# A change to a kernel

A Trainium2 kernel in raw Bass. Each change is traced through the code before it is run; then its result is given, and at the end why.

## The inputs

From the reference program:

~~~python
kernel_name = 'mk_vit_tower_d2_tok_img1024_r4_2649e9'
~~~

The reference program's inputs, by name, type and shape:

~~~text
x: float32 [16, 3, 96, 96]
L0_tok_W: float32 [256, 768]
L0_tok_b: float32 [256]
L0_tok_cls_token: float32 [1, 1, 256]
L0_tok_pos_embed: float32 [1, 37, 256]
L0_attn_w_kv_down: float32 [256, 128]
L0_attn_w_kv_up: float32 [128, 2048]
L0_attn_w_q: float32 [256, 1024]
L0_attn_w_out: float32 [1024, 256]
L0_ffn_gate_w: float32 [8, 256]
L0_ffn_w_gate: float32 [8, 1024, 256]
L0_ffn_w_up: float32 [8, 1024, 256]
L0_ffn_w_down: float32 [8, 256, 1024]
L1_attn_ln1_g: float32 [256]
L1_attn_ln1_b: float32 [256]
L1_attn_Wq: float32 [256, 1024]
L1_attn_Wk: float32 [256, 1024]
L1_attn_Wv: float32 [256, 1024]
L1_attn_Wo: float32 [1024, 256]
L1_attn_ln2_g: float32 [256]
L1_attn_ln2_b: float32 [256]
L1_attn_Wf1: float32 [256, 1024]
L1_attn_Wf2: float32 [1024, 256]
L1_ffn_norm_scale: float32 [256]
L1_ffn_w_router: float32 [8, 256]
L1_ffn_w_up: float32 [8, 1024, 256]
L1_ffn_w_down: float32 [8, 256, 512]
~~~

## The kernel

This version passes the check below. Parts that the changes do not touch are left out, as marked.

~~~python
from contextlib import ExitStack
import concourse.bass as bass
from concourse import mybir
ALU = mybir.AluOpType
ACT = mybir.ActivationFunctionType
AXX = mybir.AxisListType.X
F32 = mybir.dt.float32
U32 = mybir.dt.uint32
P = 128
IMAGES, D, SEQ = 16, 256, 37
TOK = IMAGES * SEQ
KD = D // P
NG, TG = IMAGES // 2, 2 * SEQ
GROUPS = [(TG * g, TG) for g in range(NG)]
TILES = [(t, min(P, TOK - t)) for t in range(0, TOK, P)]
NT = len(TILES)
HALF = TOK // 2
PD = 768
KP = PD // P
HEADS, DH = 16, 64
HD = HEADS * DH
KH = HD // P
RANK = 128
HU = 8
UNITS = NG * HEADS // HU
LAG = 3
NPM = LAG + 1
EXPERTS = 8
PICKS = SEQ // EXPERTS * 2
I0 = 1024
K0 = I0 // P
I1 = 512
# ... lines 33 to 38 stand in the diff
W0 = 2 * KD * I0 + K0 * D
W1 = KD * 2 * I1 + K1 * D
BANK = 512
CONST = {}
# ... lines 43 to 49 stand in the diff
GAIN1, BIAS1, GAIN2, BIAS2, NSCALE = range(5)
def column_pieces(t0, n):
    out = []
    if t0 < BANK:
        w = min(n, BANK - t0)
        out.append((lambda m: m, lambda m: t0, 0, w))
    if t0 + n > BANK:
        a = max(t0, BANK)
        out.append((lambda m: 2, lambda m: a - BANK + m * (TOK - BANK), a - t0, t0 + n - a))
    return out
def vit_tower(nc, patches, tok_w, add_a, add_b, w_q, w_kvd, w_kvu, w_out, gate_w, w_e0,
              l1_wq, l1_wk, l1_wv, l1_wo, l1_wf1, l1_wf2, params, router, w_e1, consts, out):
    with ExitStack() as ctx:
        base = (nc.sbuf_base + 31) // 32 * 32
        end = nc.sbuf_usable_end
        def put(name, shape, offset, dt=F32):
            size = 4
            for n in shape[1:]:
                size *= n
            return nc.alloc_sbuf_tensor_at(name, shape, dt, offset=offset), offset + (size + 31) // 32 * 32
        def sem(name):
            return ctx.enter_context(nc.semaphore(name))
        at = base
        cst, at = put("cst", [P, NCONST], at)
        ones, at = put("ones", [P, P], at)
        neg_half, at = put("neg_half", [P, 1], at)
        par, at = put("par", [P, KD, 5], at)
        gw, at = put("gw", [P, KD, EXPERTS], at)
        rw, at = put("rw", [P, KD, EXPERTS], at)
        stat = []
        for n in range(6):
            s_, at = put(f"stat{n}", [P, 8, 12], at)
            stat.append(s_)
        att_small, at = put("att_small", [P, 2, NPM, 3, HU], at)
        rsm, at = put("rsm", [P, 4, 8 * 8], at)
# ... lines 85 to 91 stand in the diff
        h2, r_ = put("h2", [P, NT, D], rows_at)
        z, r_ = put("z", [P, NT, D], r_)
        nrm, r_ = put("nrm", [P, NT, D], r_)
# ... lines 95 to 101 stand in the diff
        v, at = put("v", [P, NG, HD], at)
        pm, at = put("pm", [P, NPM, HU * TG], at)
        pt, at = put("pt", [P, 2, HU * TG], at)
        B_end = at
        b = B
# ... lines 107 to 111 left out
        xin, b = put("xin", [P, KD, EXPERTS * P], b)
        spread, b = put("spread", [P, EXPERTS, TOK], b)
        hid0, b = put("hid0", [P, 3, K0, P], b)
        sg0, b = put("sg0", [P, 2, BANK], b)
        xe, b = put("xe", [P, D], b)
# ... lines 117 to 126 stand in the diff
        xn1, b = put("xn1", [P, NT, D], b)
# ... lines 128 to 134 stand in the diff
        C = at
        wq0, c_ = put("wq0", [P, KD, HD], C)
        wkvd, c_ = put("wkvd", [P, KD, RANK], c_)
        wkvu, c_ = put("wkvu", [P, 2 * HD], c_)
        wout, c_ = put("wout", [P, KH, D], c_)
        wq1, at = put("wq1", [P, KD, HD], C)
        wk1, at = put("wk1", [P, KD, HD], at)
        wv1, at = put("wv1", [P, KD, HD], at)
        wo1, at = put("wo1", [P, KH, D], at)
        at = max(at, c_)
        E = at
        slot0 = []
        for n in range(2):
            s_, at = put(f"slot0_{n}", [P, W0], at)
            slot0.append(s_)
        slot0.append(put("slot0_2", [P, W0], slot2_at)[0])
        E1 = E + W0 * 4
        assert at <= end, (at, end)
        pat, e_ = put("pat", [P, 2, KP, HALF], E1)
        wtok, e_ = put("wtok", [P, KP, D], e_)
# ... lines 155 to 164 stand in the diff
        addp, _ = put("addp", [P, 2, D], B)
        ps = ctx.enter_context(nc.psum_tensor("ps", [P, 8, BANK], F32))
        def const(name, rows=P):
            a, z_ = CONST[name]
            return cst[0:rows, a:z_]
        ident = const("ident")
        d_const, d_par = sem("d_const"), sem("d_par")
# ... lines 172 to 178 stand in the diff
        class Rows:
            def __init__(self, name):
                self.made, self.added = sem(name + "_made"), sem(name + "_added")
                self.var, self.rstd = sem(name + "_var"), sem(name + "_rstd")
                self.var2, self.rstd2 = sem(name + "_var2"), sem(name + "_rstd2")
                self.normed, self.turned, self.xt = sem(name + "_normed"), sem(name + "_turned"), sem(name + "_xt")
        r_tok, r_out0, r_mid, r_out1, r_ffn = [Rows(n) for n in ("tok", "out0", "mid", "out1", "ffn")]
        class Att:
            def __init__(self, name):
                self.made = sem(name + "_proj")
                self.by_act, self.by_dve = sem(name + "_by_act"), sem(name + "_by_dve")
                self.relu = sem(name + "_relu")
                self.scored, self.masked, self.maxed = sem(name + "_scored"), sem(name + "_masked"), sem(name + "_maxed")
                self.shifted, self.expd, self.summed = sem(name + "_shifted"), sem(name + "_expd"), sem(name + "_summed")
                self.p, self.pt_made, self.pt = sem(name + "_p"), sem(name + "_pt_made"), sem(name + "_pt")
                self.y_made, self.y = sem(name + "_y_made"), sem(name + "_y")
        a0, a1 = Att("a0"), Att("a1")
        logits0, shifted0, exped0 = sem("logits0"), sem("shifted0"), sem("exped0")
        apad_set, affinity_made, d_ready, picks_made, onehot_set = (
            sem("apad_set"), sem("affinity_made"), sem("d_ready"), sem("picks_made"), sem("onehot_set"))
        gathered, xin_act, xin_dve, pick_cols, spread_set = (
            sem("gathered"), sem("xin_act"), sem("xin_dve"), sem("pick_cols"), sem("spread_set"))
        gu0, silu0, hid0_set, down0, xe_set, comb0 = (
# ... lines 202 to 216 stand in the diff
            sp.dma_start(addp[0:TG, 1, :], add_b).then_inc(d_add, 16)
            sp.dma_start(cst[:], consts).then_inc(d_const, 16)
            sp.dma_start(pat[:, 1], patches[1]).then_inc(d_pat[1], 16)
            sp.dma_start(wkvd[:], w_kvd).then_inc(d_qkv, 16)
            sp.dma_start(wq0[:], w_q).then_inc(d_qkv, 16)
            sp.dma_start(wkvu[:], w_kvu).then_inc(d_qkv, 16)
            sp.dma_start(wout[:], w_out).then_inc(d_out0, 16)
            sp.dma_start(gw[:], gate_w).then_inc(d_gw, 16)
# ... lines 225 to 230 stand in the diff
            sp.dma_start(slot0[2][:], w_e0[2]).then_inc(d_e0[2], 16)
            for e in range(3, EXPERTS):
                sp.wait_ge(down0, e - 2)
                sp.dma_start(slot0[e % 3][:], w_e0[e]).then_inc(d_e0[e % 3], 16)
                if e == 4:
                    for dst, src in ((wq1, l1_wq), (wk1, l1_wk), (wv1, l1_wv), (wo1, l1_wo)):
                        sp.dma_start(dst[:], src).then_inc(d_l1, 16)
            sp.wait_ge(down0, EXPERTS)
            sp.dma_start(wf1[:], l1_wf1).then_inc(d_ffn, 16)
# ... lines 240 to 253 stand in the diff
        lat = xt_b
        for c in range(2):
            jobs0.append(([(wkvd[:, k, :], half(xt_a, c)[k]) for k in range(KD)],
                          lat[:, 0, c * HALF:(c + 1) * HALF], "copy"))
        for c in range(2):
            for m in range(KH):
# ... lines 260 to 284 left out
        def _(pe):
            def rows(r, tiles, product, src, step_lag=2):
                n = len(tiles)
                for s in range(n + step_lag):
                    if s < n:
                        if s >= 4:
                            pe.wait_ge(r.added, s - 3)
                        product(s, ps[0:tiles[s][1], s % 4, 0:D]).then_inc(r.made, 1)
# ... lines 293 to 298 left out
            def turn(src, size, bank):
                for k in range(KD):
                    last = nc.tensor.transpose(ps[:, bank, k * P:k * P + size], src[:, k * P:(k + 1) * P],
                                               ident[0:size, 0:size])
                return last
# ... lines 304 to 352 left out
            def product_of(lhs, rhs, blocks, tiles):
                def product(s, dst):
                    t0, size = tiles[s]
# ... lines 356 to 361 left out
            def patch_rows(g, dst):
                c, t0 = divmod(GROUPS[g][0], HALF)
# ... lines 364 to 388 left out
            fresh = [True] * 3
            for g, (t0, size) in enumerate(GROUPS):
                for m in range(KD):
                    for bank, col, off, w in column_pieces(t0, size):
                        bk = bank(m)
                        last = nc.tensor.matmul(ps[:, bk, col(m):col(m) + w], h[0:TG, g, m * P:(m + 1) * P],
                                                ident[0:TG, off:off + w], start=fresh[bk], stop=False,
                                                skip_group_check=True)
# ... lines 397 to 411 left out
            for g in range(NG):
                bank = 4 + g % 4
# ... lines 414 to 468 left out
            def h2_rows(s, dst):
                if s == 0:
                    pe.wait_ge(h2t_set, 3)
                t0, size = TILES[s]
# ... lines 473 to 476 left out
            pe.wait_ge(r_mid.xt, NT)
# ... lines 478 to 484 left out
            pe.wait_ge(r_out1.xt, NT)
            pe.wait_ge(d_ffn, 32)
            for j in range(2 * KF):
                c, m = j // KF, j % KF
                if j >= 8:
                    pe.wait_ge(ffn_act, j - 7)
                for k in range(KD):
                    last = nc.tensor.matmul(ps[:, j % 8, 0:HALF], wf1[:, k, m * P:(m + 1) * P],
                                            xt_a[:, k, c * HALF:(c + 1) * HALF], start=(k == 0), stop=(k == KD - 1))
# ... lines 494 to 505 stand in the diff
                for k in range(KD):
# ... lines 507 to 572 stand in the diff
                for i, (t0, size) in enumerate(tiles):
                    act.wait_ge(r.turned, i + 1)
                    src = ps[:, 4 + i % 2, 0:KD * P].rearrange("p (k n) -> p k n", k=KD)[:, :, 0:size]
                    if gain is None:
                        last = nc.scalar.activation(dst[:, :, t0:t0 + size], src, ACT.Copy)
                    for k in range(KD if gain is not None else 0):
                        if bias is None:
                            last = nc.scalar.activation(dst[:, k, t0:t0 + size], src[:, k, :], ACT.Copy,
                                                        scale=par[:, k, gain:gain + 1])
                        else:
                            last = nc.scalar.activation(dst[:, k, t0:t0 + size], src[:, k, :], ACT.Identity,
                                                        scale=par[:, k, gain:gain + 1],
                                                        bias=par[:, k, bias:bias + 1])
                    last.then_inc(r.xt, 1)
            def attention(a, softmax):
                for s in range(UNITS + LAG + 1):
                    u = s - LAG - 1
                    if u >= 0:
                        g, m0 = u * HU // HEADS, u * HU % HEADS // 2
                        act.wait_ge(a.y_made, u + 1)
                        nc.scalar.activation(
                            qt[:, m0:m0 + HU // 2, g * TG:(g + 1) * TG],
                            ps[:, 6, 0:4 * TG].rearrange("p (m n) -> p m n", m=4), ACT.Copy).then_inc(a.y, 1)
# ... lines 596 to 600 left out
                    if 0 <= u < UNITS:
                        act.wait_ge(a.pt_made, u + 1)
                        if u >= 2:
                            act.wait_ge(a.y_made, u - 1)
                        nc.scalar.activation(
# ... lines 606 to 611 stand in the diff
                nc.scalar.activation(dst, job_result(j, dst), ACT.Copy).then_inc(a0.by_act, 1)
            attention(a0, True)
            turned(r_out0, GROUPS, xt_a)
            act.wait_ge(shifted0, 1)
            nc.scalar.activation(rsm[0:TG, 1, :], rsm[0:TG, 0, :], ACT.Exp).then_inc(exped0, 1)
# ... lines 617 to 625 left out
            for half_ in range(2):
                act.wait_ge(gu0, half_ + 1)
                nc.scalar.activation(sg0[:, half_, :], ps[:, 4 + 2 * half_, :], ACT.Silu).then_inc(silu0, 1)
            with act.Fori(1, EXPERTS) as e:
                for half_ in range(2):
                    act.wait_ge(gu0, 2 * e + half_ + 1)
                    act.wait_ge(hid0_set, 2 * e + half_ - 1)
                    nc.scalar.activation(sg0[:, half_, :], ps[:, 4 + 2 * half_, :], ACT.Silu).then_inc(silu0, 1)
            act.wait_ge(comb0, EXPERTS)
            for n in range(2):
                nc.scalar.activation(xt_a[:, n, 0:BANK], ps[:, n, :], ACT.Copy).then_inc(h2t_set, 1)
            nc.scalar.activation(xt_a[:, :, BANK:TOK],
                                 ps[:, 2, 0:2 * (TOK - BANK)].rearrange("p (m n) -> p m n", m=2),
                                 ACT.Copy).then_inc(h2t_set, 1)
            act.wait_ge(d_par, 32)
            turned(r_mid, TILES, xt_b, GAIN1, BIAS1)
            for j in range(len(jobs1)):
                _, dst, kind = jobs1[j]
                if kind == "phi":
                    act.wait_ge(a1.made, j + 1)
                    if j >= 4:
                        act.wait_ge((a1.by_act, a1.by_dve)[j % 2], (j - 4) // 2 + 1)
                    nc.scalar.activation(phi[:, j % 4, 0, :], job_result(j, dst), ACT.Relu,
                                         scale=-1.0).then_inc(a1.relu, 1)
                    act.wait_ge(a1.relu, j + 1)
                    nc.scalar.activation(phi[:, j % 4, 1, :], phi[:, j % 4, 0, :], ACT.Exp,
                                         scale=-1.0).then_inc(a1.expd, 1)
                elif j % 2 == 0:
                    act.wait_ge(a1.made, j + 1)
                    if j == PHI:
                        act.wait_ge(a1.by_act, j // 2)
                    nc.scalar.activation(dst, job_result(j, dst), ACT.Copy).then_inc(a1.by_act, 1)
            attention(a1, False)
            turned(r_out1, TILES, xt_a, GAIN2, BIAS2)
            for j in range(2 * KF):
                c, m = j // KF, j % KF
                act.wait_ge(ffn_made, j + 1)
# ... lines 663 to 688 stand in the diff
            def link(ins):
                steps[0] += 1
                ins.then_inc(dve_step, 1)
                dve.wait_ge(dve_step, steps[0])
            def moments(src, size, s_, o=0, rms=False):
                link(nc.vector.bn_stats(s_[0:size, 0:6], src))
# ... lines 695 to 702 left out
            def rows(r, tiles, dst, addend, normed, s_):
                n = len(tiles)
                for s in range(n + 1):
                    if s < n:
                        size = tiles[s][1]
                        dve.wait_ge(r.made, s + 1)
                        nc.vector.tensor_tensor(dst[0:size, s, :], ps[0:size, s % 4, 0:D], addend(s, size),
                                                ALU.add).then_inc(r.added, 1)
                        dve.wait_ge(r.added, s + 1)
# ... lines 712 to 716 left out
            def attention(a, softmax):
                mask = const("addmask" if softmax else "mulmask", TG)
                for s in range(UNITS + 1):
                    if s < UNITS:
# ... lines 721 to 726 left out
                        for n in range(2):
                            dst = probs3[:, 4 * n:4 * n + 4, :]
                            src = ps[0:TG, 2 * (s % 2) + n, 0:4 * TG].rearrange("p (h t) -> p h t", h=4)
# ... lines 730 to 745 left out
                    if softmax and s >= 1:
                        b = (s - 1) % NPM
                        dve.wait_ge(a.expd, s)
                        link(nc.vector.tensor_reduce(att_small[0:TG, 0, b, 1, :],
                                                     pm[0:TG, b, :].rearrange("p (h t) -> p h t", h=HU), AXX, ALU.add))
# ... lines 751 to 759 stand in the diff
                nc.vector.tensor_copy(dst, job_result(j, dst)).then_inc(a0.by_dve, 1)
            dve.wait_ge(d_const, 16)
            attention(a0, True)
            rows(r_out0, GROUPS, h, lambda s, n: h[0:n, s, :], x, stat[1])
            link(nc.vector.memset(apad[:], 0.0))
# ... lines 765 to 770 left out
            nc.vector.tensor_tensor(r3[0], lg, small.unsqueeze(2).broadcast_to([TG, NG, EXPERTS]),
                                    ALU.subtract).then_inc(shifted0, 1)
# ... lines 773 to 790 left out
            link(nc.vector.tensor_scalar(loc, idf, const("base_local"), None, ALU.add))
            link(nc.vector.tensor_scalar(glo, idf, const("base_global"), None, ALU.add))
# ... lines 793 to 801 left out
            row = const("row", TG)
# ... lines 803 to 842 left out
            for j, (_, dst, kind) in enumerate(jobs1):
                done = (a1.by_act, a1.by_dve)[j % 2]
# ... lines 845 to 848 left out
                elif j % 2 == 1:
                    dve.wait_ge(a1.made, j + 1)
                    nc.vector.tensor_copy(dst, job_result(j, dst)).then_inc(done, 1)
            attention(a1, False)
            rows(r_out1, TILES, z, lambda s, n: z[0:n, s, :], nrm, stat[4])
            for s in range(NT + 2):
                if s < NT:
                    size = TILES[s][1]
                    dve.wait_ge(r_ffn.made, s + 1)
                    nc.vector.tensor_tensor(z[0:size, s, :], ps[0:size, s % 4, 0:D], z[0:size, s, :],
                                            ALU.add).then_inc(r_ffn.added, 1)
                    dve.wait_ge(r_ffn.added, s + 1)
                    link(nc.vector.tensor_tensor(h2[0:size, s, :], z[0:size, s, :], h2[0:size, s, :], ALU.add))
                    moments(h2[0:size, s, :], size, stat[5][:, s, :]).then_inc(r_ffn.var, 1)
                if 1 <= s <= NT:
                    i, size = s - 1, TILES[s - 1][1]
                    dve.wait_ge(r_ffn.rstd, i + 1)
                    link(normalise(w_rows[0:size, i, :], h2[0:size, i, :], size, stat[5][:, i, :]))
                    nc.vector.tensor_tensor(s_sum[0:size, i, :], w_rows[0:size, i, :], h2[0:size, i, :],
                                            ALU.add).then_inc(s_set, 1)
                    moments(w_rows[0:size, i, :], size, stat[0][:, i, :], rms=True).then_inc(r_ffn.var2, 1)
                if s >= 2:
                    i, size = s - 2, TILES[s - 2][1]
                    dve.wait_ge(r_ffn.rstd2, i + 1)
                    nc.vector.tensor_scalar(xn1[0:size, i, :], w_rows[0:size, i, :], stat[0][0:size, i, 9:10],
                                            None, ALU.mult).then_inc(r_ffn.normed, 1)
            sc = g_rows[:, 1, :]
            link(nc.vector.memset(sc, 0.0))
            dve.wait_ge(logits1, 1)
# ... lines 878 to 881 left out
            sc3 = sc.rearrange("p (i n) -> p i n", i=NT)
            for i in range(NT):
                last = nc.vector.max(tops[:, i, :], sc3[:, i, :])
            link(last)
            for i in range(NT):
                last = nc.vector.max_index(idx_u[:, i, :], tops[:, i, :], sc3[:, i, :])
# ... lines 888 to 929 stand in the diff
            pool.wait_ge(consts_set, 2)
            def roots(var, rstd, tiles, s_):
                for i, (_, size) in enumerate(tiles):
                    root(i, size, var, rstd, s_)
            def root(i, size, var, rstd, s_):
# ... lines 935 to 937 left out
            def attention(a, softmax):
                shape = [TG, HU, TG]
                for s in range(UNITS + 2):
                    if s >= 2:
# ... lines 942 to 944 left out
                        nc.gpsimd.tensor_tensor(p3, p3, att_small[0:TG, 0 if softmax else 1, b, 2, :].unsqueeze(2)
                                                .broadcast_to(shape), ALU.mult).then_inc(a.p, 1)
                    if softmax and s < UNITS:
                        p3 = pm[0:TG, s % NPM, :].rearrange("p (h t) -> p h t", h=HU)
                        pool.wait_ge(a.maxed, s + 1)
                        nc.gpsimd.tensor_tensor(p3, p3, att_small[0:TG, 0, s % NPM, 0, :].unsqueeze(2)
                                                .broadcast_to(shape), ALU.subtract).then_inc(a.shifted, 1)
# ... lines 952 to 955 left out
            for e in range(EXPERTS):
                nc.gpsimd.tensor_scalar(spread[:, e, :], const("tokens"), picks[:, 4, e:e + 1], None,
                                        ALU.is_equal).then_inc(spread_set, 1)
            def two(r, s_a, s_b):
                for s in range(NT + 1):
                    if s < NT:
                        root(s, TILES[s][1], r.var, r.rstd, s_a)
                    if s >= 1:
                        root(s - 1, TILES[s - 1][1], r.var2, r.rstd2, s_b)
            two(r_mid, stat[2], stat[3])
# ... lines 966 to 985 stand in the diff
    p = np.arange(P)
    def put(name, value):
        a, b = CONST[name]
        c[0:value.shape[0], a:b] = value
    t = np.arange(TG)
# ... lines 991 to 994 left out
    put("same_image", p[:, None] // EXPERTS == np.arange(IMAGES)[None, :])
    put("same_expert", p[:, None] % EXPERTS == np.arange(EXPERTS)[None, :])
    put("fold", t[:, None] % SEQ == np.arange(SEQ)[None, :])
    put("which", t[:, None] // SEQ == np.arange(2)[None, :])
    put("row", p[:, None])
# ... lines 1000 to 1005 stand in the diff
    import numpy as np
    import concourse.bacc as _bacc
    from concourse import mybir as _mybir
    from concourse.bass_utils import run_bass_kernel_spmd as _run
    a = {k: np.asarray(v) for k, v in inputs.items()}
    f = np.float32
    def blocks(w):
# ... lines 1013 to 1019 left out
    cls, pos = a["L0_tok_cls_token"][0], a["L0_tok_pos_embed"][0]
# ... lines 1021 to 1024 left out
    E = EXPERTS
# ... lines 1026 to 1034 left out
    arrays = {
# ... lines 1036 to 1039 left out
        "l1_wq": blocks(a["L1_attn_Wq"]), "l1_wk": blocks(a["L1_attn_Wk"]), "l1_wv": blocks(a["L1_attn_Wv"]),
        "l1_wo": blocks(a["L1_attn_Wo"]), "l1_wf1": blocks(a["L1_attn_Wf1"]), "l1_wf2": blocks(a["L1_attn_Wf2"]),
        "params": blocks(params), "router": blocks(a["L1_ffn_w_router"].T), "w_e1": e1,
        "consts": _constants(),
    }
    arrays = {k: np.ascontiguousarray(v) for k, v in arrays.items()}
# ... lines 1046 to 1053 stand in the diff
~~~

## The check

Each version is built for the chip and then run in the instruction-level simulator with its race detector on. The run must end, and the outputs must be finite and agree with the reference within bounds. A version can fail by a data race, a semaphore race, a deadlock, NaN or inf, wrong values, a read of memory that it has not written, or a refusal by the build. The simulator fills memory that was never written with NaN and refuses most reads of bytes that still belong to an earlier tile. The race detector takes semaphore waits and drains, with what follows from them, as order. Queue order serves between TensorE's matmuls and transposes, except in the row-tile case below; on another engine it does not order a compute instruction's write after an earlier compute instruction's read, whatever the distance. It also counts as data races, when nothing orders them, two engines on one PSUM bank and 32-partition quadrant, reads included; two matmuls from different row tiles of one tiling mode into one bank and quadrant; and two Pool instructions in which different Q7 cores both read or both write the same 16 partitions, the cores being counted from each operand's start partition. A wait on an engine's compute instruction covers its earlier compute instructions. Most reads of SBUF or PSUM bytes last written under another tensor's name are refused, padding included.

## Change 1, to the kernel above

~~~diff
--- before.py
+++ after.py
@@ -33,6 +33,7 @@
 K1 = I1 // P
 DF = 1024
 KF = DF // P
+BLOCKS = (2 * TOK + EXPERTS * (P - 1)) // P
 EPS_LN, EPS_RMS, EPS_DEN = 1e-5, 1e-6, 1e-6
 SCALE = DH ** -0.5
 MASKED = -1e30
@@ -43,7 +44,8 @@
 _at = 0
 for _name, _width in [("ident", P), ("addmask", TG), ("mulmask", TG), ("same_image", IMAGES),
                       ("same_expert", EXPERTS), ("fold", SEQ), ("which", 2), ("row", 1),
-                      ("base_local", 1), ("base_global", 1), ("tokens", TOK), ("experts", EXPERTS)]:
+                      ("base_local", 1), ("base_global", 1), ("tokens", TOK), ("experts", EXPERTS),
+                      ("before", P)]:
     CONST[_name] = (_at, _at + _width)
     _at += _width
 NCONST = _at
@@ -85,7 +87,6 @@
         idx_u, at = put("idx_u", [P, NT, 8], at, U32)
         picks, at = put("picks", [P, 6, NT * 8], at)
         g_rows, at = put("g_rows", [P, 4, NT * 8], at)
-        gt, at = put("gt", [P, TOK], at)
         rows_at = at
         h, at = put("h", [P, NG, D], at)
         x, at = put("x", [P, NG, D], at)
@@ -95,7 +96,9 @@
         assert r_ <= at
         xt_a, at = put("xt_a", [P, KD, TOK], at)
         xt_b, at = put("xt_b", [P, KD, TOK], at)
-        st, at = put("st", [P, KD, TOK], at)
+        rank, at = put("rank", [P, 6, NT * EXPERTS], at)
+        pos, at = put("pos", [P, 2, NT], at, U32)
+        bounds, at = put("bounds", [P, 2, EXPERTS], at, mybir.dt.int32)
         B = at
         qt, at = put("qt", [P, KH, TOK], at)
         kt, at = put("kt", [P, KH, TOK], at)
@@ -117,10 +120,13 @@
         slot2_at = b
         assert b + W0 * 4 <= B_end, (b + W0 * 4, B_end)
         b = B
-        gbc, b = put("gbc", [P, EXPERTS, TOK], b)
-        hid1, b = put("hid1", [P, 2, K1, TOK], b)
-        sg1, b = put("sg1", [P, 4, HALF], b)
-        ug1, b = put("ug1", [P, 4, HALF], b)
+        xblk, b = put("xblk", [P, D], B + 32 * 1024)
+        xbt, b = put("xbt", [P, KD, P], b)
+        hid1, b = put("hid1", [P, K1, P], b)
+        sg1, b = put("sg1", [P, 2, 2 * P], b)
+        yblk, b = put("yblk", [P, D], b)
+        picked, b = put("picked", [P, 2, NT, D], b)
+        orow, b = put("orow", [P, NT, D], b)
         assert b <= B + 64 * 1024
         b = B + 64 * 1024
         s_sum, b = put("s_sum", [P, NT, D], b)
@@ -128,7 +134,7 @@
         w_rows, b = put("w_rows", [P, NT, D], b)
         assert b <= B_end
         ft, b = put("ft", [P, KF, TOK], B)
-        oute, b = put("oute", [P, KD, TOK], b)
+        zeros, _ = put("zeros", [P, BLOCKS + 2, D], B + KH * TOK * 2 * 4)
         phi, b = put("phi", [P, 4, 2, HALF], B + (KH * TOK * 2 + NG * HD) * 4)
         assert b <= B_end
         at = B_end
@@ -155,10 +161,10 @@
         assert e_ <= at
         slot1 = []
         e_ = E
-        for n in range(2):
+        for n in range(4):
             s_, e_ = put(f"slot1_{n}", [P, W1], e_)
             slot1.append(s_)
-        assert e_ <= E1
+        assert e_ <= at and E + 2 * W1 * 4 == E1
         wf1, e_ = put("wf1", [P, KD, DF], E1)
         wf2, e_ = put("wf2", [P, KF, D], e_)
         assert e_ <= at
@@ -172,7 +178,7 @@
         d_add, d_tok, d_qkv, d_out0, d_gw = sem("d_add"), sem("d_tok"), sem("d_qkv"), sem("d_out0"), sem("d_gw")
         d_pat = [sem("d_pat_0"), sem("d_pat_1")]
         d_e0 = [sem(f"d_e0_{n}") for n in range(3)]
-        d_e1 = [sem("d_e1_0"), sem("d_e1_1")]
+        d_e1 = [sem(f"d_e1_{n}") for n in range(4)]
         d_l1, d_ffn, d_final = sem("d_l1"), sem("d_ffn"), sem("d_final")
         consts_set = sem("consts_set")
         dve_step = sem("dve_step")
@@ -202,15 +208,26 @@
             sem("gu0"), sem("silu0"), sem("hid0_set"), sem("down0"), sem("xe_set"), sem("comb0"))
         h2t_set = sem("h2t_set")
         ffn_made, ffn_act = sem("hidden_made"), sem("hidden_act")
-        s_set, s_turned, st_set = sem("s_set"), sem("s_turned"), sem("st_set")
-        logits1, logits_out, diff1, exped1, gates_set, gt_made, gt_set = (
-            sem("logits1"), sem("logits_out"), sem("diff1"), sem("exped1"), sem("gates_set"), sem("gt_made"), sem("gt_set"))
-        gbc_made, gbc_set = sem("gbc_made"), sem("gbc_set")
-        gu1, silu1, ug_set, hid1_set, down1 = sem("gu1"), sem("silu1"), sem("ug_set"), sem("hid1_set"), sem("down1")
-        out_set = sem("out_set")
+        s_set, zeros_set, d_zeroed = sem("s_set"), sem("zeros_set"), sem("d_zeroed")
+        logits1, diff1, exped1, chosen_set, ranked, bounds_set = (
+            sem("logits1"), sem("diff1"), sem("exped1"), sem("chosen_set"), sem("ranked"), sem("bounds_set"))
+        d_sorted, d_xblk, x_turned, xbt_set = sem("d_sorted"), sem("d_xblk"), sem("x_turned"), sem("xbt_set")
+        gu1, silu1, hid1_set, down1, y_set, d_y, pos_set, out_set = (
+            sem("gu1"), sem("silu1"), sem("hid1_set"), sem("down1"), sem("y_set"), sem("d_y"), sem("pos_set"),
+            sem("out_set"))
+        stored = sem("stored")
+        d_picked = [sem("d_picked_0"), sem("d_picked_1")]
+        xs = nc.dram_tensor("xs", ((BLOCKS + 2) * P, D), F32, kind="Internal").ap()
         block = ctx.enter_context(nc.Block())
         @block.sync
         def _(sp):
+            def store_blocks(e, e_last):
+                first = sp.value_load(bounds[0:1, 0, e:e + 1], min_val=0, max_val=BLOCKS)
+                last = sp.value_load(bounds[0:1, 1, e_last:e_last + 1], min_val=1, max_val=BLOCKS)
+                with sp.Fori(first, last) as b:
+                    sp.wait_ge(y_set, b + 2)
+                    sp.dma_start(xs[bass.ds(b * P, P), :], yblk[:]).then_inc(d_y, 16)
+                return last
             sp.dma_start(pat[:, 0], patches[0]).then_inc(d_pat[0], 16)
             sp.dma_start(wtok[:], tok_w).then_inc(d_tok, 16)
             sp.dma_start(addp[0:TG, 0, :], add_a).then_inc(d_add, 16)
@@ -225,6 +242,8 @@
             sp.dma_start(rw[:], router).then_inc(d_par, 16)
             sp.dma_start(par[:], params).then_inc(d_par, 16)
             sp.dma_start(slot0[0][:], w_e0[0]).then_inc(d_e0[0], 16)
+            sp.wait_ge(zeros_set, 1)
+            sp.dma_start(xs.rearrange("(n p) d -> p n d", p=P), zeros[:]).then_inc(d_zeroed, 16)
             sp.wait_ge(r_tok.made, NG)
             sp.dma_start(slot0[1][:], w_e0[1]).then_inc(d_e0[1], 16)
             sp.wait_ge(r_out0.made, NG)
@@ -240,14 +259,20 @@
             sp.dma_start(wf2[:], l1_wf2).then_inc(d_ffn, 16)
             for n in range(2):
                 sp.dma_start(slot1[n][:], w_e1[n]).then_inc(d_e1[n], 16)
-            with sp.Fori(0, EXPERTS // 2 - 1) as i:
-                for n in range(2):
-                    sp.wait_ge(down1, 2 * i + n + 1)
-                    src = w_e1[bass.ds(2 * i + n + 2, 1)].rearrange("e p w -> (e p) w")
-                    sp.dma_start(slot1[n][:], src).then_inc(d_e1[n], 16)
-            sp.wait_ge(out_set, 3)
-            sp.dma_start(out.rearrange("(k p) t -> p k t", p=P), oute[:]).then_inc(d_final, 16)
-            sp.wait_ge(d_final, 16)
+            sp.wait_ge(r_ffn.made, NT)
+            for n in range(2, 4):
+                sp.dma_start(slot1[n][:], w_e1[n]).then_inc(d_e1[n], 16)
+            sp.wait_ge(bounds_set, 1)
+            for n in range(4):
+                store_blocks(n, n)
+                sp.dma_start(slot1[n][:], w_e1[n + 4]).then_inc(d_e1[n], 16)
+            blocks_end = store_blocks(4, EXPERTS - 1)
+            sp.wait_ge(d_y, 16 * blocks_end + 16)
+            sp.sem_inc(stored, 1)
+            for i in range(NT - 1):
+                sp.wait_ge(out_set, i + 1)
+                sp.dma_start(out[i * P:(i + 1) * P, :], orow[:, i, :]).then_inc(d_final, 16)
+            sp.wait_ge(d_final, 16 * NT)
         def half(src, c):
             return [src[:, k, c * HALF:(c + 1) * HALF] for k in range(KD)]
         jobs0 = []
@@ -494,12 +519,6 @@
                 last.then_inc(ffn_made, 1)
             pe.wait_ge(ffn_act, 2 * KF)
             rows(r_ffn, TILES, product_of(ft, wf2, KF, TILES), xn1)
-            pe.wait_ge(r_ffn.added, NT)
-            for i, (t0, size) in enumerate(TILES):
-                pe.wait_ge(s_set, i + 1)
-                if i == 4:
-                    pe.wait_ge(st_set, 1)
-                turn(s_sum[0:size, i, :], size, i % 4).then_inc(s_turned, 1)
             pe.wait_ge(r_ffn.xt, NT)
             pe.wait_ge(d_par, 32)
             for i, (t0, size) in enumerate(TILES):
@@ -507,66 +526,48 @@
                     last = nc.tensor.matmul(ps[0:size, 6, i * EXPERTS:(i + 1) * EXPERTS], xt_b[:, k, t0:t0 + size],
                                             rw[:, k, :], start=(k == 0), stop=(k == KD - 1))
             last.then_inc(logits1, 1)
-            def gate_up1(n, e, c, m, i=None):
-                j = c * K1 + m
-                if e is None or 8 * e + j >= 2:
-                    pe.wait_ge(ug_set, 8 * (e if e is not None else i) + j - 1)
-                    pe.wait_ge(silu1, 8 * (e if e is not None else i) + j - 1)
-                for w in range(2):
-                    for k in range(KD):
-                        a = k * 2 * I1 + w * I1 + m * P
-                        last = nc.tensor.matmul(ps[:, 4 + 2 * (j % 2) + w, 0:HALF], slot1[n][:, a:a + P],
-                                                xt_b[:, k, c * HALF:(c + 1) * HALF],
-                                                start=(k == 0), stop=(k == KD - 1))
-                last.then_inc(gu1, 1)
-            def down_product1(n, done, first=False):
-                pe.wait_ge(hid1_set, 8 * done)
-                fresh = [first] * 3
-                for m in range(KD):
-                    for k in range(K1):
-                        a = KD * 2 * I1 + k * D + m * P
-                        for bank, col, off, w in column_pieces(0, TOK):
-                            last = nc.tensor.matmul(ps[:, bank(m), col(m):col(m) + w], slot1[n][:, a:a + P],
-                                                    hid1[:, n, k, off:off + w], start=fresh[bank(m)], stop=False,
-                                                    skip_group_check=True)
-                            fresh[bank(m)] = False
-                last.then_inc(down1, 1)
-            pe.wait_ge(gates_set, 1)
-            for i, (t0, size) in enumerate(TILES):
-                last = nc.tensor.transpose(ps[0:EXPERTS, 6 + i // 4, t0 % BANK:t0 % BANK + size],
-                                           g_rows[0:size, 0, i * EXPERTS:(i + 1) * EXPERTS], ident[0:size, 0:size])
-            last.then_inc(gt_made, 1)
-            pe.wait_ge(gt_set, 2)
-            pe.wait_ge(st_set, NT)
-            for e in range(EXPERTS):
-                if e >= 2:
-                    pe.wait_ge(gbc_set, e - 1)
-                sel = ident[0:EXPERTS, e:e + 1].broadcast_to([EXPERTS, P])
-                for c in range(2):
-                    last = nc.tensor.matmul(ps[:, 2 * (e % 2) + c, 0:HALF], sel,
-                                            gt[0:EXPERTS, c * HALF:(c + 1) * HALF], start=True, stop=True)
-                last.then_inc(gbc_made, 1)
-            pe.wait_ge(gbc_set, EXPERTS)
-            blocks = [(c, m) for c in range(2) for m in range(K1)]
-            pe.wait_ge(d_e1[0], 16)
-            for c, m in blocks:
-                gate_up1(0, 0, c, m)
-            pe.wait_ge(d_e1[1], 16)
-            for c, m in blocks[0:4]:
-                gate_up1(1, 1, c, m)
-            down_product1(0, 1, first=True)
-            for c, m in blocks[4:8]:
-                gate_up1(1, 1, c, m)
-            with pe.Fori(1, EXPERTS // 2) as i:
-                for n in range(2):
-                    e = 2 * i + n
-                    pe.wait_ge(d_e1[n], 16 * i + 16)
-                    for c, m in blocks[0:4]:
-                        gate_up1(n, None, c, m, e)
-                    down_product1(1 - n, e)
-                    for c, m in blocks[4:8]:
-                        gate_up1(n, None, c, m, e)
-            down_product1(1, EXPERTS)
+            pe.wait_ge(chosen_set, 1)
+            for i in range(NT):
+                for f in range(i + 1):
+                    k = TILES[f][1]
+                    last = nc.tensor.matmul(ps[:, 4, i * EXPERTS:(i + 1) * EXPERTS],
+                                            (const("before") if f == i else ones)[0:k, :],
+                                            rank[0:k, 2, f * EXPERTS:(f + 1) * EXPERTS], start=(f == 0), stop=(f == i))
+            for f in range(NT):
+                k = TILES[f][1]
+                last = nc.tensor.matmul(ps[:, 5, 0:EXPERTS], ones[0:k, :], rank[0:k, 2, f * EXPERTS:(f + 1) * EXPERTS],
+                                        start=(f == 0), stop=(f == NT - 1))
+            last.then_inc(ranked, 1)
+            def turn_block(landed):
+                pe.wait_ge(d_xblk, landed)
+                turn(xblk, P, 2).then_inc(x_turned, 1)
+            pe.wait_ge(bounds_set, 1)
+            turn_block(16)
+            with pe.Fori(0, EXPERTS // 4) as i:
+                for n in range(4):
+                    first = pe.value_load(bounds[0:1, 0, bass.ds(4 * i + n, 1)], min_val=0, max_val=BLOCKS)
+                    end = pe.value_load(bounds[0:1, 1, bass.ds(4 * i + n, 1)], min_val=1, max_val=BLOCKS)
+                    with pe.Fori(first, end) as b:
+                        pe.wait_ge(d_e1[n], 16 * i + 16)
+                        pe.wait_ge(xbt_set, b + 1)
+                        for half_ in range(2):
+                            for w in range(2):
+                                for m in range(2):
+                                    for k in range(KD):
+                                        a = k * 2 * I1 + w * I1 + (2 * half_ + m) * P
+                                        last = nc.tensor.matmul(ps[:, 4 + 2 * half_ + w, m * P:(m + 1) * P],
+                                                                slot1[n][:, a:a + P], xbt[:, k, :],
+                                                                start=(k == 0), stop=(k == KD - 1))
+                            last.then_inc(gu1, 1)
+                        turn_block(16 * b + 32)
+                        pe.wait_ge(y_set, b + 1)
+                        for k in range(K1):
+                            if k % 2 == 0:
+                                pe.wait_ge(hid1_set, 2 * b + 1 + k // 2)
+                            a = KD * 2 * I1 + k * D
+                            last = nc.tensor.matmul(ps[:, 0, 0:D], hid1[:, k, :], slot1[n][:, a:a + D],
+                                                    start=(k == 0), stop=(k == K1 - 1))
+                        last.then_inc(down1, 1)
         @block.scalar
         def _(act):
             def turned(r, tiles, dst, gain=None, bias=None):
@@ -606,6 +607,7 @@
                             pt[0:TG, u % 2, :].rearrange("p (b n) -> p b n", b=2),
                             ps[0:TG, 4:6, 0:4 * TG], ACT.Copy).then_inc(a.pt, 1)
             turned(r_tok, GROUPS, xt_a)
+            act.wait_ge(d_zeroed, 16)
             for j in range(0, len(jobs0), 2):
                 act.wait_ge(a0.made, j + 1)
                 dst = jobs0[j][1]
@@ -663,26 +665,34 @@
                 nc.scalar.activation(ft[:, m, c * HALF:(c + 1) * HALF], ps[:, j % 8, 0:HALF],
                                      ACT.Gelu).then_inc(ffn_act, 1)
             turned(r_ffn, TILES, xt_b, NSCALE)
-            for i, (t0, size) in enumerate(TILES):
-                act.wait_ge(s_turned, i + 1)
-                src = ps[:, i % 4, 0:KD * P].rearrange("p (k n) -> p k n", k=KD)[:, :, 0:size]
-                nc.scalar.activation(st[:, :, t0:t0 + size], src, ACT.Copy).then_inc(st_set, 1)
             act.wait_ge(diff1, 1)
             nc.scalar.activation(picks[:, 3, 0:NT], picks[:, 2, 0:NT], ACT.Exp).then_inc(exped1, 1)
-            for e in range(EXPERTS):
-                act.wait_ge(gbc_made, e + 1)
-                nc.scalar.activation(gbc[:, e, :].rearrange("p (c n) -> p c n", c=2),
-                                     ps[:, 2 * (e % 2):2 * (e % 2) + 2, 0:HALF], ACT.Copy).then_inc(gbc_set, 1)
-            def silus1(i, first):
-                for j in range(8):
-                    act.wait_ge(gu1, 8 * i + j + 1)
-                    if not first or j >= 4:
-                        act.wait_ge(hid1_set, 8 * i + j - 3)
-                    nc.scalar.activation(sg1[:, j % 4, :], ps[:, 5 + 2 * (j % 2), 0:HALF],
-                                         ACT.Silu).then_inc(silu1, 1)
-            silus1(0, True)
-            with act.Fori(1, EXPERTS) as i:
-                silus1(i, False)
+            def load_block(row):
+                src = xs[bass.ds(row, P), :] if not isinstance(row, int) else xs[row:row + P, :]
+                act.dma_start(xblk[:], src).then_inc(d_xblk, 16)
+            def scaled_block():
+                for k in range(KD):
+                    last = nc.scalar.activation(xbt[:, k, :], ps[:, 2, k * P:(k + 1) * P], ACT.Copy,
+                                                scale=par[:, k, NSCALE:NSCALE + 1])
+                last.then_inc(xbt_set, 1)
+            act.wait_ge(bounds_set, 1)
+            act.wait_ge(d_sorted, 32 * NT)
+            load_block(0)
+            act.wait_ge(x_turned, 1)
+            scaled_block()
+            load_block(P)
+            blocks_end = act.value_load(bounds[0:1, 1, EXPERTS - 1:EXPERTS], min_val=1, max_val=BLOCKS)
+            with act.Fori(0, blocks_end) as b:
+                for half_ in range(2):
+                    act.wait_ge(gu1, 2 * b + half_ + 1)
+                    nc.scalar.activation(sg1[:, half_, :], ps[:, 5 + 2 * half_, 0:2 * P], ACT.Silu).then_inc(silu1, 1)
+                act.wait_ge(x_turned, b + 2)
+                scaled_block()
+                load_block((b + 2) * P)
+            act.wait_ge(d_xblk, 16 * blocks_end + 32)
+            full = (NT - 1) * P
+            act.wait_ge(out_set, NT)
+            act.dma_start(out[full:TOK, :], orow[0:TOK - full, NT - 1, :]).then_inc(d_final, 16)
         @block.vector
         def _(dve):
             steps = [0]
@@ -751,9 +761,11 @@
                         nc.vector.reciprocal(att_small[0:TG, 0, b, 2, :], att_small[0:TG, 0, b, 1, :])\
                             .then_inc(a.summed, 1)
             nc.vector.memset(ones[:], 1.0).then_inc(consts_set, 1)
+            nc.vector.memset(zeros[:], 0.0).then_inc(zeros_set, 1)
             dve.wait_ge(d_add, 32)
             link(nc.vector.tensor_tensor(addp[0:TG, 0, :], addp[0:TG, 0, :], addp[0:TG, 1, :], ALU.add))
             rows(r_tok, GROUPS, h, lambda s, n: addp[0:TG, 0, :], x, stat[0])
+            dve.wait_ge(d_zeroed, 16)
             for j in range(1, len(jobs0), 2):
                 dve.wait_ge(a0.made, j + 1)
                 dst = jobs0[j][1]
@@ -888,42 +900,57 @@
             link(last)
             idf1 = picks[:, 1, :].rearrange("p (i n) -> p i n", i=NT)
             link(nc.vector.tensor_copy(idf1, idx_u[:]))
+            shape = [P, NT, EXPERTS]
+            rk = [rank[:, n, :].rearrange("p (i n) -> p i n", i=NT) for n in range(6)]
+            for n in range(2):
+                last = nc.vector.tensor_tensor(rk[n], const("experts").unsqueeze(1).broadcast_to(shape),
+                                               idf1[:, :, n:n + 1].broadcast_to(shape), ALU.is_equal)
+            link(last)
+            nc.vector.tensor_tensor(rk[2], rk[0], rk[1], ALU.add).then_inc(chosen_set, 1)
             nc.vector.tensor_tensor(picks[:, 2, 0:NT], tops[:, :, 1], tops[:, :, 0], ALU.subtract).then_inc(diff1, 1)
+            dve.wait_ge(ranked, 1)
+            count, used, last_block, first_block, base_row = [g_rows[:, n, 0:EXPERTS] for n in range(4)] + [
+                g_rows[:, 0, EXPERTS:2 * EXPERTS]]
+            link(nc.vector.tensor_copy(count, ps[:, 5, 0:EXPERTS]))
+            link(nc.vector.memset(used, 1.0))
+            for full in range(P, TOK, P):
+                link(nc.vector.scalar_tensor_tensor(used, count, float(full), used, ALU.is_gt, ALU.add))
+            link(nc.vector.tensor_tensor_scan(last_block, ones[:, 0:EXPERTS], used, 0.0, ALU.mult, ALU.add))
+            link(nc.vector.tensor_tensor(first_block, last_block, used, ALU.subtract))
+            nc.vector.tensor_copy(bounds[:, 0, :], first_block)
+            nc.vector.tensor_copy(bounds[:, 1, :], last_block).then_inc(bounds_set, 1)
+            link(nc.vector.tensor_scalar(base_row, first_block, float(P), None, ALU.mult))
+            link(nc.vector.tensor_tensor(rk[3], ps[:, 4, 0:NT * EXPERTS].rearrange("p (i n) -> p i n", i=NT),
+                                         base_row.unsqueeze(1).broadcast_to(shape), ALU.add))
+            for n in range(2):
+                link(nc.vector.tensor_tensor(rk[4], rk[3], rk[n], ALU.mult))
+                link(nc.vector.tensor_reduce(picks[:, 4, n * NT:(n + 1) * NT], rk[4], AXX, ALU.add))
+            nc.vector.tensor_copy(pos[:].rearrange("p n i -> p (n i)"), picks[:, 4, 0:2 * NT]).then_inc(pos_set, 1)
             dve.wait_ge(exped1, 1)
-            link(nc.vector.tensor_scalar(picks[:, 4, 0:NT], picks[:, 3, 0:NT], 1.0, None, ALU.add))
-            link(nc.vector.reciprocal(picks[:, 5, 0:NT], picks[:, 4, 0:NT]))
-            link(nc.vector.tensor_tensor(picks[:, 5, 8:8 + NT], picks[:, 5, 0:NT], picks[:, 3, 0:NT], ALU.mult))
-            shape = [P, NT, EXPERTS]
-            ge = [g_rows[:, n, :].rearrange("p (i n) -> p i n", i=NT) for n in range(4)]
-            for n in range(2):
-                link(nc.vector.tensor_tensor(ge[2 + n], const("experts").unsqueeze(1).broadcast_to(shape),
-                                             idf1[:, :, n:n + 1].broadcast_to(shape), ALU.is_equal))
-                weight = picks[:, 5, 8 * n:8 * n + NT].unsqueeze(2).broadcast_to(shape)
-                link(nc.vector.tensor_tensor(ge[2 + n], ge[2 + n], weight, ALU.mult))
-            nc.vector.tensor_tensor(ge[0], ge[2], ge[3], ALU.add).then_inc(gates_set, 1)
-            dve.wait_ge(gt_made, 1)
-            nc.vector.tensor_copy(gt[0:EXPERTS, 0:BANK], ps[0:EXPERTS, 6, 0:BANK]).then_inc(gt_set, 1)
-            nc.vector.tensor_copy(gt[0:EXPERTS, BANK:TOK], ps[0:EXPERTS, 7, 0:TOK - BANK]).then_inc(gt_set, 1)
-            dve.wait_ge(gbc_set, EXPERTS)
-            def gated_up(i, first):
-                for j in range(8):
-                    c = j // K1
-                    dve.wait_ge(gu1, 8 * i + j + 1)
-                    if not first or j >= 4:
-                        dve.wait_ge(hid1_set, 8 * i + j - 3)
-                    nc.vector.tensor_tensor(ug1[:, j % 4, :], ps[:, 4 + 2 * (j % 2), 0:HALF],
-                                            gbc[:].rearrange("p e t -> p (e t)")[:, bass.ds(i * TOK + c * HALF, HALF)],
-                                            ALU.mult).then_inc(ug_set, 1)
-            gated_up(0, True)
-            with dve.Fori(1, EXPERTS) as i:
-                gated_up(i, False)
-            dve.wait_ge(down1, EXPERTS)
-            for m in range(KD):
-                nc.vector.tensor_tensor(oute[:, m, 0:BANK], ps[:, m, :], st[:, m, 0:BANK], ALU.add)\
-                    .then_inc(out_set, 1)
-            nc.vector.tensor_tensor(oute[:, :, BANK:TOK],
-                                    ps[:, 2, 0:2 * (TOK - BANK)].rearrange("p (m n) -> p m n", m=2),
-                                    st[:, :, BANK:TOK], ALU.add).then_inc(out_set, 1)
+            link(nc.vector.tensor_scalar(picks[:, 0, 0:NT], picks[:, 3, 0:NT], 1.0, None, ALU.add))
+            link(nc.vector.reciprocal(picks[:, 5, 0:NT], picks[:, 0, 0:NT]))
+            link(nc.vector.tensor_tensor(picks[:, 5, NT:2 * NT], picks[:, 5, 0:NT], picks[:, 3, 0:NT], ALU.mult))
+            dve.sem_inc(y_set, 1)
+            blocks_end = dve.value_load(bounds[0:1, 1, EXPERTS - 1:EXPERTS], min_val=1, max_val=BLOCKS)
+            with dve.Fori(0, blocks_end) as b:
+                for half_ in range(2):
+                    dve.wait_ge(silu1, 2 * b + half_ + 1)
+                    nc.vector.tensor_tensor(hid1[:, 2 * half_:2 * half_ + 2, :].rearrange("p k t -> p (k t)"),
+                                            sg1[:, half_, :], ps[:, 4 + 2 * half_, 0:2 * P], ALU.mult)\
+                        .then_inc(hid1_set, 1)
+                dve.wait_ge(down1, b + 1)
+                dve.wait_ge(d_y, 16 * b + 16)
+                nc.vector.tensor_copy(yblk[:], ps[:, 0, 0:D]).then_inc(y_set, 1)
+            dve.wait_ge(s_set, NT)
+            for i, (_, size) in enumerate(TILES):
+                for n in range(2):
+                    dve.wait_ge(d_picked[n], 16 * (i + 1))
+                    last = nc.vector.scalar_tensor_tensor(
+                        orow[0:size, i, :] if n else s_sum[0:size, i, :], picked[0:size, n, i, :],
+                        picks[0:size, 5, n * NT + i:n * NT + i + 1], s_sum[0:size, i, :], ALU.mult, ALU.add)
+                    if n == 0:
+                        link(last)
+                last.then_inc(out_set, 1)
         @block.gpsimd
         def _(pool):
             nc.gpsimd.memset(neg_half[:], -0.5).then_inc(consts_set, 1)
@@ -966,20 +993,21 @@
             attention(a1, False)
             roots(r_out1.var, r_out1.rstd, TILES, stat[4])
             two(r_ffn, stat[5], stat[0])
-            def hidden1(i, n, first=False):
-                for j in range(8):
-                    c, m = j // K1, j % K1
-                    pool.wait_ge(silu1, 8 * i + j + 1)
-                    pool.wait_ge(ug_set, 8 * i + j + 1)
-                    if not first:
-                        pool.wait_ge(down1, i - 1)
-                    nc.gpsimd.tensor_tensor(hid1[:, n, m, c * HALF:(c + 1) * HALF], ug1[:, j % 4, :],
-                                            sg1[:, j % 4, :], ALU.mult).then_inc(hid1_set, 1)
-            hidden1(0, 0, True)
-            hidden1(1, 1, True)
-            with pool.Fori(1, EXPERTS // 2) as i:
+            pool.wait_ge(d_zeroed, 16)
+            pool.wait_ge(pos_set, 1)
+            for i, (_, size) in enumerate(TILES):
                 for n in range(2):
-                    hidden1(2 * i + n, n)
+                    nc.gpsimd.indirect_dma_start(
+                        out=xs, out_offset=bass.IndirectOffsetOnAxis(ap=pos[0:size, n, i:i + 1], axis=0),
+                        in_=xn1[0:size, i, :], in_offset=None).then_inc(d_sorted, 16)
+            pool.sem_inc(d_y, 16)
+            pool.wait_ge(stored, 1)
+            for i, (_, size) in enumerate(TILES):
+                for n in range(2):
+                    nc.gpsimd.indirect_dma_start(
+                        out=picked[0:size, n, i, :], out_offset=None, in_=xs,
+                        in_offset=bass.IndirectOffsetOnAxis(ap=pos[0:size, n, i:i + 1], axis=0))\
+                        .then_inc(d_picked[n], 16)
 def _constants():
     import numpy as np
     c = np.zeros((P, NCONST), np.float32)
@@ -1000,6 +1028,7 @@
     put("base_local", SEQ * (p[:, None] // EXPERTS % 2))
     put("base_global", SEQ * (p[:, None] // EXPERTS))
     put("tokens", np.broadcast_to(np.arange(TOK)[None, :], (P, TOK)))
+    put("before", p[:, None] < p[None, :])
     put("experts", np.broadcast_to(np.arange(EXPERTS)[None, :], (P, EXPERTS)))
     return c
 def kernel(**inputs):
@@ -1046,8 +1075,7 @@
     nc = _bacc.Bacc("TRN2", target_bir_lowering=False, num_devices=1)
     args = [nc.dram_tensor(k, v.shape, _mybir.dt.from_np(v.dtype), kind="ExternalInput").ap()
             for k, v in arrays.items()]
-    args.append(nc.dram_tensor("out_t", (D, TOK), F32, kind="ExternalOutput").ap())
+    args.append(nc.dram_tensor("out_rows", (TOK, D), F32, kind="ExternalOutput").ap())
     vit_tower(nc, *args)
     r = _run(nc, [arrays], core_ids=[0])
-    got = r.results[0]["out_t"]
-    return np.ascontiguousarray(got.reshape(D, IMAGES, SEQ).transpose(1, 2, 0))
+    return np.ascontiguousarray(r.results[0]["out_rows"].reshape(IMAGES, SEQ, D))
~~~

### Trace

1. The diff, in order.
- `BLOCKS` = (1184 + 1016)//128 = 17, and a `before` constant of 128 columns is added.
- `gt` and `st` go. `rank`, `pos` (U32) and `bounds` (int32) arrive.
- `xblk`, `xbt`, `hid1`, `sg1`, `yblk`, `picked`, `orow` sit from B+32 KiB. `zeros` [P,19,256] sits at B+37888. `slot1` grows to 4 slots.
- New semaphores and DRAM `xs` of 19·128 rows are added.
- SP zeroes `xs`, stores blocks, reloads slots and writes rows out.
- PE ranks tokens into banks 4 and 5, then loops over blocks using banks 0, 2 and 4 to 7.
- ACT zero-waits, loads blocks, scales them, runs silu, and issues the last output DMA.
- DVE computes positions and bounds, then products, then the combine.
- Pool scatters and gathers through `pos`.
- The host output layout changes to rows.

2. Space. The new B buffers take 1024+1024+2048+2048+1024+10240+5120 = 22528 bytes, which fits the 32 KiB below B+64 KiB. W1 is 3072 words, so four slots take 49152 bytes, equal to two W0 slots (2·24576). The persistent area loses 7104 bytes and gains about 1600.

3. Does `zeros` clash with a live buffer? It spans B+37888 to B+57344, under `v`. ACT and DVE write `v` only after `wait_ge(d_zeroed, 16)`. `addp` ends at B+2048. Closed.

4. Slots 2 and 3 lie over `wf1` and `wf2`. SP first executes `sp.wait_ge(r_ffn.made, NT)`, and PE has then finished reading both. Closed.

5. Ranking. `before` is p<m, so the product gives the exclusive count inside a tile, and `ones` adds the earlier tiles. k is 128 except 80 for the last. Groups in bank 4 run one after another on disjoint columns, so a start flag clears no open sum. ACT's reads of banks 4 and 5 are closed by `r_ffn.xt`.

6. Block counts. `used` starts at 1 and adds one for each of 128, 256, 384 and 512 exceeded, which is ceil(count/128) with a minimum of 1. The worst sum is at most floor(2208/128) = 17, zero-count experts included. The scan gives running ends and the subtraction gives starts. `bounds` stays within the declared limits.

7. DVE reads bank 4 for `rk[3]` after raising `bounds_set`. Can PE overwrite bank 4 first? PE's first block matmul waits `xbt_set` 1, which needs `x_turned` 1, `d_xblk` 16, then ACT's `d_sorted` 160, then Pool's `pos_set`. DVE's read precedes `pos_set`. Closed. DVE's own `value_load(bounds)` follows several `link` waits on later DVE instructions, which cover the bounds writes.

8. Scatter. Each token/pick row is unique: base·128 plus rank. Ten DMAs raise `d_sorted` to 160 and ACT waits `32 * NT` = 160, the full total. `d_zeroed` precedes them. Rows not scattered stay zero, so no NaN enters a block.

9. Block loop, b=0. Block 0 is turned and `xbt_set` is 1. `load_block(P)` brings `d_xblk` to 32. PE writes banks 4 to 7, then `turn_block(32)` raises `x_turned` to 2. ACT waits `b + 2` = 2, scales, and loads block 2. The `xbt` overwrite follows `x_turned`, which PE raises after the gate/up matmuls. Only one `xblk` load is in flight at a time.
- Trip 5: PE needs `xbt_set` 6, `d_xblk` 112 and `y_set` 6. All are produced by trip 4 or earlier.
- Last, b=16: the load is of block 18, the final one of 19. ACT ends on 16·17+32 = 304, which is 19 loads.

10. PSUM and buffers across trips. PE's next gate/up follows its wait for `hid1_set` 2b+2, hence both silus and both products. DVE leaves the trip only after `down1` b+1, so `hid1` is safe. Bank 0 is guarded by `y_set` b+1 and bank 2 by `xbt_set` b+1. DVE reads banks 4 and 6 while ACT reads 5, 7 and 2, which are separate banks.

11. Math. w=1 lands in banks 5 and 7 and is silued; w=0 is the multiplier. `hid1[:, k, :]` as stationary against the D columns of the down weight gives token rows. `NSCALE` is applied in `scaled_block`, since `xn1` lacks it. Padding rows give zero.

12. `d_y`: Pool gives 16, and DVE at b=0 needs 16. Store 0 needs `y_set` 2, which follows that wait, so a store cannot stand in for Pool's increment. At b=1 DVE needs 32, with one store in flight. Clean. Each expert has at least one block, so SP's wait for `y_set` b+2 covers the slot reads before a reload. The in-place store of block b follows PE's wait for its load.

13. Gather. Pool issues ten DMAs after `stored`, with no wait among them. Five raise `d_picked[0]` and five raise `d_picked[1]`, by 16 each. DVE executes `dve.wait_ge(d_picked[n], 16 * (i + 1))`, that is 16, 32, 48, 64, 80. Can `d_picked[0]` reach 16 before gather i=0 has landed? The Trainium skill's DMA page states that 16 engines each post their own +1, that one queue does not order completions, and that with two DMAs in flight on one semaphore a wait for 16·(k+1) can pass before DMA k has landed. Nothing here holds gather i=1 until gather i=0 completes. The wait at 16 can thus be met by a mix of increments, and only the wait for 80 is a total. DVE then reads `picked[0:size, n, i, :]`. This does not close.

14. Do the other shared DMA semaphores have the same shape? `d_final` is waited at 80, its total. `d_sorted` is waited at its total. `d_e1[n]` has a reload only after its first load was consumed. `d_xblk` and `d_y` have one DMA in flight. The fault is peculiar to `d_picked`.

15. Combine and output. The weights in `picks[:, 5, 0:10]` are linked. `orow` rows go out after `out_set` i+1, the last 80 rows from ACT after `out_set` 5. The values would be right if the gathers landed in order.

16. Weighing. Sizes, values, loop counts and PSUM use all close. What remains is step 13: partial waits on a semaphore shared by five concurrent gathers. It is doubtful only if the checker treats Pool's DMA queue as completing in order. The forecast is a semaphore race at DVE's `d_picked` waits.

Verdict before the run: it fails with a semaphore race (chance of passing: 37 in 100).

### Result

The version failed with a semaphore race.

~~~text
SemaphoreRace: DVE (I-4404) waits for semaphore $240 d_picked_0 >= 16, which can be met by Pool (I-4655) (incremented it to 16) and also by Pool (I-4679) (incremented it to 80): on hardware the wait may pass after either.
~~~

## Trying a fix

Step 13 found this fault. The message's I-4404 is DVE's wait for `d_picked_0` at 16; Pool's I-4655 brings it to 16 and I-4679 to 80, both unheld by that wait. `d_picked_1` has the same shape. Both waits must count all `NT` gathers, without new semaphores.

~~~diff
--- before.py
+++ after.py
@@ -945,5 +945,5 @@
             for i, (_, size) in enumerate(TILES):
                 for n in range(2):
-                    dve.wait_ge(d_picked[n], 16 * (i + 1))
+                    dve.wait_ge(d_picked[n], 16 * NT)
                     last = nc.vector.scalar_tensor_tensor(
                         orow[0:size, i, :] if n else s_sum[0:size, i, :], picked[0:size, n, i, :],
~~~

Each semaphore receives five increments of 16, so 80 is its total and no increment is left over to stand in for another. Pool issues every gather after `stored` and waits for nothing in the combine, so no cycle arises. Buffers and counts stay as they were. The remaining risk is a fault in the block loop or the in-place stores that this report hid; the trace closes those, which favours a pass. Chance of passing: 82 in 100.

The patched version passed the check.

The run confirms that waiting for the total on both semaphores closes the race and that the rest passes; the patched version was not run on a chip. The patch cures the fault but adds more order than needed: tile 0's combine now waits for tile 4's gathers, an overlap given up. "Both waits must count all `NT` gathers" is too strong: Pool could instead hold back each next gather, also without new semaphores.

## Why change 1 failed

The rule that decides is the one on the Trainium skill's DMA page: a DMA's 16 arrive as separate +1 steps from engines that finish independently, so with several DMAs in flight on one semaphore, a threshold below the total can be filled by later ones.

Before the change the final combine used no gathers. DVE added the result from PSUM and `st` behind `down1`, which PE raised after its own wait for `st_set`, so no wait of the combine counted part of a set of DMAs.

A chip is exposed too: DVE could read `picked` before its rows land. The same skill page reports stale partitions on trn2 from this pattern in one test program. This kernel on a chip: not run.

The trace in hindsight. Step 13 decided it, and it holds. The result settles the doubt left in step 16, whether the checker treats Pool's DMA queue as completing in order: it does not. Step 14's sorting also fits the patched version, which leaves `d_final`, `d_sorted`, `d_xblk`, `d_y` and `d_e1` unchanged. They are waited at a total or have one DMA in flight.

To carry over. When a change issues several DMAs on one semaphore and consumes them one at a time, compare each wait with the sum of all increments that may have been issued by then, those already landed included. Leave out an increment that is ordered after the wait or after the increments that the wait counts: it cannot stand in for them. A wait below that sum that a mix of increments can meet can be cured by raising it to the sum, by its own semaphore, or by a wait that holds back the next DMA.
